# A change to a kernel

A Trainium2 kernel in raw Bass. Each change is traced through the code before it is run; then its result is given, and at the end why.

## The inputs

From the reference program:

~~~python
kernel_name = 'mk_flamingo_gated_d2_seqx_r4_42fb79'
~~~

The reference program's inputs, by name, type and shape:

~~~text
x: float32 [32, 128, 256]
ctx_1024: float32 [32, 128, 256]
fside_BxS2_0: float32 [32, 128]
g_xattn: float32 [2]
g_ffn: float32 [2]
L0_xattn_w_q: float32 [256, 256]
L0_xattn_b_q: float32 [256]
L0_xattn_w_k: float32 [256, 256]
L0_xattn_b_k: float32 [256]
L0_xattn_w_v: float32 [256, 256]
L0_xattn_b_v: float32 [256]
L0_xattn_w_o: float32 [256, 256]
L0_xattn_b_o: float32 [256]
L0_ffn_gamma: float32 [256]
L0_ffn_beta: float32 [256]
L0_ffn_Wg: float32 [8, 256]
L0_ffn_bg: float32 [8]
L0_ffn_W1: float32 [8, 1024, 256]
L0_ffn_b1: float32 [8, 1024]
L0_ffn_W2: float32 [8, 256, 1024]
L0_ffn_b2: float32 [8, 256]
L1_xattn_Wq: float32 [256, 256]
L1_xattn_Wk: float32 [256, 256]
L1_xattn_Wv: float32 [256, 256]
L1_xattn_Wo: float32 [256, 256]
L1_ffn_slot_query: float32 [1, 16, 256]
L1_ffn_d_Wq: float32 [256, 256]
L1_ffn_d_Wk: float32 [256, 256]
L1_ffn_d_Wv: float32 [256, 256]
L1_ffn_d_Wo: float32 [256, 256]
L1_ffn_d_bq: float32 [256]
L1_ffn_d_bk: float32 [256]
L1_ffn_d_bv: float32 [256]
L1_ffn_d_bo: float32 [256]
L1_ffn_c_Wq: float32 [256, 256]
L1_ffn_c_Wk: float32 [256, 256]
L1_ffn_c_Wv: float32 [256, 256]
L1_ffn_c_Wo: float32 [256, 256]
L1_ffn_c_bq: float32 [256]
L1_ffn_c_bk: float32 [256]
L1_ffn_c_bv: float32 [256]
L1_ffn_c_bo: float32 [256]
L1_ffn_e_ln_g: float32 [16, 256]
L1_ffn_e_ln_b: float32 [16, 256]
L1_ffn_e_W1: float32 [16, 256, 1024]
L1_ffn_e_b1: float32 [16, 1024]
L1_ffn_e_Wg: float32 [16, 256, 1024]
L1_ffn_e_bg: float32 [16, 1024]
L1_ffn_e_W2: float32 [16, 1024, 256]
L1_ffn_e_b2: float32 [16, 256]
~~~

## The kernel

This version passes the check below. Parts that the changes do not touch are left out, as marked.

~~~python
import itertools
from contextlib import ExitStack
import numpy as np
import concourse.bass as bass
from concourse import mybir
ALU = mybir.AluOpType
ACT = mybir.ActivationFunctionType
AX = mybir.AxisListType.X
F32 = mybir.dt.float32
I32 = mybir.dt.int32
U32 = mybir.dt.uint32
F32R = mybir.dt.float32r
BF16 = mybir.dt.bfloat16
P = 128
B, D, H = 32, 256, 16
DH = D // H
C = D // P
HC = H // C
G = 4
E0, F0 = 8, 1024
E1, F1, NS = 16, 1024, 16
# ... lines 22 to 28 stand in the diff
DUMP = E0 * ROWS_EACH
ARENA = 33776
# ... lines 31 to 37 stand in the diff
class Track:
    def __init__(self, sem, steps, items, base=0):
        self.sem, self.steps, self.items, self.base = sem, steps, items, base
    def at(self, item, step):
        if isinstance(item, int):
            item = min(item, self.items - 1)
        return item * len(self.steps) + (self.steps.index(step) + 1 + self.base)
def build(nc, a, out):
    ctx = ExitStack()
    with ctx:
        def sb(name, shape, dt=F32):
            return ctx.enter_context(nc.sbuf_tensor(name, shape, dt))
        def sem(name):
            return ctx.enter_context(nc.semaphore(name))
# ... lines 52 to 54 left out
        w_sb = sb("w_sb", [P, len(WEIGHTS), C, D])
# ... lines 56 to 60 left out
        gates = sb("gates", [P, 4])
        tg = sb("tg", [P, 4])
        qcol = sb("qcol", [P, 3, C])
# ... lines 64 to 68 left out
        bvm = sb("bvm", [P, C, 2])
        pick = sb("pick", [P, 4, P], BF16)
        ident_b = sb("ident_b", [P, P], BF16)
# ... lines 72 to 77 stand in the diff
        slot_f = sb("slot_f", [P, 2, B])
        slot_i = sb("slot_i", [P, 2, B], I32)
        next_row = sb("next_row", [P, E0])
# ... lines 81 to 85 left out
        arena_at = nc.sbuf_base
        arena = sb("arena", [P, ARENA])
        cv = {}
        at = 0
# ... lines 90 to 94 left out
        col = {n: col_sb[:, i] for i, n in enumerate(COLS)}
        place = [0]
        def carve(*shape):
            n = int(np.prod(shape))
            v = arena[:, place[0]:place[0] + n]
            place[0] += n
            if len(shape) > 1:
                names = [f"d{i}" for i in range(len(shape))]
                v = v.rearrange(f"p ({' '.join(names)}) -> p {' '.join(names)}", **dict(zip(names[1:], shape[1:])))
            return v
        def rounded(name, first, *shape):
            return nc.alloc_sbuf_tensor_at(name, [P, *shape], F32R, offset=arena_at + 4 * first)
        ctxT = carve(2, C, P)
# ... lines 108 to 110 left out
        kbd = carve(3, C, 2, P)
        pT = carve(G, 4 * P)
        vz = carve(3, H, 2, DH)
# ... lines 114 to 119 left out
        m2 = nc.alloc_sbuf_tensor_at("m2", [P, G, 8, 4], BF16, offset=arena_at + 4 * place[0])
# ... lines 121 to 142 left out
        place[0] = max(place[0], 13568)
# ... lines 144 to 151 left out
        place[0] = ring_end
        route_at = place[0]
# ... lines 154 to 167 left out
        shift2 = carve(E0)
        nblk = carve(E0)
# ... lines 170 to 175 stand in the diff
        dst = carve(E0)
        ucmp = carve(UNITS, E0)
        uprod = carve(UNITS, E0)
# ... lines 179 to 183 left out
        place[0] = 0
# ... lines 185 to 194 left out
        assert place[0] <= attention_end, place[0]
        place[0] = max(attention_used, 12224)
# ... lines 197 to 206 stand in the diff
        sc = carve(C, P)
        pn = carve(C, P)
        pnT = carve(C, P)
        mk = carve(C, HC, NS)
        smx = carve(2)
# ... lines 212 to 225 stand in the diff
        hT = carve(C, 4, P)
        us = carve(F1)
        gs = carve(F1)
# ... lines 229 to 232 left out
        mv1 = carve(2)
        rs1 = carve(2)
# ... lines 235 to 250 stand in the diff
        cpT = carve(2, 2 * C, P)
        cout = carve(2, 2, D)
# ... lines 253 to 255 left out
        psS = ctx.enter_context(nc.psum_tensor("psS", [P, 2, 512], F32))
        psT = ctx.enter_context(nc.psum_tensor("psT", [P, 2, 512], F32))
        ps = [psS[:, 0, :], psS[:, 1, :], psT[:, 0, :], psT[:, 1, :]]
# ... lines 259 to 275 left out
        def pipeline(eng, body, first=-2, last=B + 4, steady=(4, B - 2)):
# ... lines 277 to 280 left out
                body(2 * j + 1, 1)
            for k in range(steady[1], last):
# ... lines 283 to 289 stand in the diff
        ld_ring_sw = [sem(f"ld_ring_sw{i}") for i in range(RING)]
        ring_ready, first_hi = sem("ring_ready"), sem("first_hi")
# ... lines 292 to 305 left out
        def attention(L):
# ... lines 307 to 309 left out
            ld_ctx = [sem(n + "ld_ctx0"), sem(n + "ld_ctx1")]
            pre_p = track(n + "pre_p", "K V xT Q")
            s_p = track(n + "s_p", "h0 h1")
# ... lines 313 to 318 left out
            m_a = track(n + "m_a", "mT")
# ... lines 320 to 322 left out
            out_v = track(n + "out_v", "den att x")
# ... lines 324 to 333 left out
            else:
# ... lines 335 to 341 left out
                x2_p = track(n + "x2_p", "pT av")
                x2_a = track(n + "x2_a", "pT")
# ... lines 344 to 355 stand in the diff
                        sp.dma_start(w_sb[:, 4:].rearrange("p n c d -> p (n c d)"), a["weights"][:, 4 * C * D:])\
                            .then_inc(ld_w, 16)
                    if not A and 0 <= k < EARLY_SETS:
                        sp.dma_start(set_at(k).rearrange("p e f -> p (e f)"), a["wset"][k]).then_inc(ld_set[k], 16)
                    if not A and k == EARLY_SETS:
                        sp.dma_start(dead[:, 0:12 * P], a["slots"]).then_inc(ld_slots, 16)
# ... lines 362 to 370 stand in the diff
                    if valid(k + 3) and k + 3 >= 2:
                        i = k + 3
                        before(sp, pre_p.sem, pre_p.at(k + 1, "V"))
                        sp.dma_start(ctxT[:, i % 2].rearrange("p c t -> p (c t)"), a["ctxT"][i]).then_inc(ld_ctx[i % 2], 16)
                if not A:
                    for s in st_x:
                        sp.wait_ge(s, 8 * B)
            def tensor(pe):
                def scores(k, h):
                    if valid(k):
                        if h == 0:
                            pe.wait_ge(pre_a.sem, pre_a.at(k, "Q"))
                            before(pe, mx_v.sem, mx_v.at(k - 1, "h1"))
                        else:
# ... lines 385 to 392 stand in the diff
                            pe.wait_ge(m_a.sem, m_a.at(k - 1, "mT"))
# ... lines 394 to 396 left out
                    for c in range(C):
                        if valid(k):
# ... lines 399 to 402 left out
                            if c == 1:
                                last.then_inc(s_p.sem, 1)
# ... lines 405 to 411 left out
                    if valid(k - 1):
                        for j in range(4):
                            for b in range(2):
                                p = slice(32 * (2 - 2 * h + b), 32 * (2 - 2 * h + b) + 32)
                                last = nc.tensor.matmul(psT[:, b, j * P:(j + 1) * P], pick[p, j, :], mT[p, :],
# ... lines 417 to 422 stand in the diff
                    scores(k, 0)
                    if valid(k - 2):
                        pe.wait_ge(av_a.sem, av_a.at(k - 2, "av"))
                        before(pe, out_v.sem, out_v.at(k - 3, "x"))
# ... lines 427 to 429 left out
                    if valid(k + 1):
                        pe.wait_ge(ld_ctx[(k + 1) % 2], dma_at(k + 1, (k + 1) % 2))
                        before(pe, m_a.sem, m_a.at(k - 1, "mT"))
                        before(pe, pre_a.sem, pre_a.at(k, "Q"))
# ... lines 434 to 437 left out
                        last.then_inc(pre_p.sem, 1)
# ... lines 439 to 441 left out
                        last.then_inc(pre_p.sem, 1)
# ... lines 443 to 473 left out
                        before(pe, rk_v.sem, rk_v.at(k - 4, "run") if valid(k - 4) else 0)
# ... lines 475 to 513 left out
                        before(pe, x2_a.sem, x2_a.at(k - 5, "pT"))
# ... lines 515 to 519 left out
                        pe.wait_ge(x2_a.sem, x2_a.at(k - 5, "pT"))
# ... lines 521 to 527 left out
                        before(pe, pre_a.sem, pre_a.at(k + 1, "Q"))
# ... lines 529 to 536 left out
                            before(pe, rk_v.sem, rk_v.at(k - 4, "run") if valid(k - 4) else 0)
# ... lines 538 to 545 left out
            def scalar(act):
                for k in steps:
# ... lines 548 to 584 left out
                        before(act, pre_p.sem, pre_p.at(k, "Q"))
                        nc.scalar.copy(xT.rearrange("p c t -> p (c t)"), ps[5][:, 0:D]).then_inc(pre_a.sem, 1)
                    if valid(k - 2):
                        act.wait_ge(o_p.sem, o_p.at(k - 2, "aT"))
                        before(act, o_p.sem, o_p.at(k - 3, "O"))
                        nc.scalar.copy(aT.rearrange("p c t -> p (c t)"), ps[7][:, 0:D]).then_inc(av_a.sem, 1)
                    if A and valid(k - 3):
                        act.wait_ge(rt_p.sem, rt_p.at(k - 3, "xnT"))
                        nc.scalar.copy(xnT.rearrange("p c t -> p (c t)"), ps[4][:, 0:D]).then_inc(rt_a.sem, 1)
                    if valid(k - 1):
                        act.wait_ge(st_p.sem, st_p.at(k - 1, "b"))
                        nc.scalar.activation(pT[:, 0:2, :], psT[:, :, :], ACT.Exp,
                                             bias=0.0 if A else fsT[:, k - 1:k]).then_inc(ex_a.sem, 1)
                    if not A and k == B + 4:
                        queries_out(act, 0, 6)
                    if not A and valid(k - 5):
                        act.wait_ge(x2_p.sem, x2_p.at(k - 5, "pT"))
                        before(act, x2_p.sem, x2_p.at(k - 6, "av"))
                        nc.scalar.copy(pnT.rearrange("p c t -> p (c t)"), ps[5][:, 0:D]).then_inc(x2_a.sem, 1)
                    if valid(k + 1):
                        act.wait_ge(pre_p.sem, pre_p.at(k + 1, "Q"))
# ... lines 606 to 610 left out
                    if valid(k):
                        act.wait_ge(m_p.sem, m_p.at(k, "mT"))
                        nc.scalar.copy(mT[:, :], ps[6][:, 0:P]).then_inc(m_a.sem, 1)
                    if not A and valid(k - 4):
                        act.wait_ge(x1_v.sem, x1_v.at(k - 4, "neg"))
                        before(act, x2_v.sem, x2_v.at(k - 5, "pn"))
                        for c in range(C):
# ... lines 618 to 624 stand in the diff
                        nc.vector.bn_stats(stat[:, 1, :], x_all[:, ln_i + 1]).then_inc(n2_v.sem, 1)
                    if A and valid(sl_i):
# ... lines 627 to 638 left out
                        nc.vector.scalar_tensor_tensor(out=rv, in0=cv["lnmul"], scalar=mv[:, 1, 1:2], in1=cv["lnadd"],
                                                       op0=ALU.mult, op1=ALU.add).then_inc(n2_v.sem, 1)
                    if not A and valid(sl_i):
                        dve.wait_ge(x1_a.sem, x1_a.at(sl_i, "e1"))
                        nc.vector.reciprocal(srz, sz).then_inc(x2_v.sem, 1)
                        dve.wait_ge(x2_v.sem, x2_v.at(sl_i, "rz"))
                        before(dve, x2_p.sem, x2_p.at(sl_i - 1, "pT"))
                        nc.vector.tensor_tensor(pn, sc, srz[:, :, None].to_broadcast([P, C, P]), ALU.mult)\
                            .then_inc(x2_v.sem, 1)
                    if valid(cur):
                        dve.wait_ge(s_p.sem, s_p.at(k, "h0"))
# ... lines 650 to 652 left out
                    if not A and valid(ln_i):
                        dve.wait_ge(out_v.sem, out_v.at(ln_i, "x"))
# ... lines 655 to 697 left out
                        dve.wait_ge(rk_v.sem, rk_v.at(sl_i, "run"))
# ... lines 699 to 712 left out
                        dve.wait_ge(s_p.sem, s_p.at(k, "h1"))
                        nc.vector.tensor_reduce(mx[:, 2:4, :], psS.rearrange("p b (j t) -> p b j t", j=4), AX, ALU.max,
                                                negate=True).then_inc(mx_v.sem, 1)
                        dve.wait_ge(mx_v.sem, mx_v.at(k, "h1"))
# ... lines 717 to 762 left out
                    if not A and valid(sl_i):
                        dve.wait_ge(x2_p.sem, x2_p.at(sl_i, "av"))
                        before(dve, x2_v.sem, x2_v.at(sl_i - 1, "sum"))
                        nc.vector.tensor_tensor(mk, ps[5][:, 0:D].rearrange("p (c h s) -> p c h s", c=C, h=HC),
                                                cv["mask8"][:, None, :, None].to_broadcast([P, C, HC, NS]),
                                                ALU.mult).then_inc(x2_v.sem, 1)
# ... lines 769 to 773 left out
                    if not A and valid(sl_i):
                        dve.wait_ge(x2_v.sem, x2_v.at(sl_i, "mask"))
                        nc.vector.tensor_reduce(oT_all[:, :, :, sl_i], mk.rearrange("p c h s -> p c s h"), AX,
                                                ALU.add).then_inc(x2_v.sem, 1)
# ... lines 778 to 784 left out
            def gpsimd(pool):
# ... lines 786 to 789 left out
                def gather(i):
                    before(pool, mix_v.sem, mix_v.at(i - 2, "y1"))
                    for c in range(2):
                        nc.gpsimd.indirect_dma_start(out=yg[:, i % 2, c, :], out_offset=None, in_=ys_dram[:, :],
                                                     in_offset=bass.IndirectOffsetOnAxis(
# ... lines 795 to 800 stand in the diff
                    if not A and valid(k + 3) and k >= -1:
                        gather(k + 3)
                    if A and valid(k - 3):
                        pool.wait_ge(n2_v.sem, n2_v.at(k - 3, "rv"))
                        before(pool, n2_v.sem, n2_v.at(k - 4, "shift"))
                        nc.gpsimd.tensor_tensor(rq, rv, mhalf[:, :].to_broadcast([P, 2]), ALU.pow).then_inc(n2_g.sem, 1)
# ... lines 807 to 839 left out
        def routing():
            def sync(sp):
                sp.wait_ge(a0_last["o"].sem, a0_last["o"].at(B - 1, "O"))
                sp.dma_start(b1_sb.rearrange("p e f -> p (e f)"), a["b1"].partition_broadcast(P)).then_inc(ld_b1, 16)
                sp.wait_ge(route_v.sem, route_v.at(0, "rows"))
                rows = nc.values_load_multi_w_load_instructions(next_i[0:1, 0:E0], engines=[sp.engine],
                                                                min_val=0, max_val=DUMP)[1]
                for e in range(E0):
                    sp.dma_start(xs_dram[bass.ds(rows[e], P), :], zero[:, :])\
                        .then_inc(tails, 16)
            def vector(dve):
# ... lines 851 to 854 left out
                dve.wait_ge(a0_last["run"].sem, a0_last["run"].at(B - 1, "run"))
# ... lines 856 to 883 left out
                tt(ex, top_val[:, :, :], top_val[:, :, 0, None].to_broadcast([P, B, E0]), ALU.subtract).then_inc(s, 1)
            def scalar(act):
                act.wait_ge(route_v.sem, route_v.at(0, "ex"))
                nc.scalar.activation(ex.rearrange("p b e -> p (b e)"), ex.rearrange("p b e -> p (b e)"), ACT.Exp)\
                    .then_inc(route_a, 1)
# ... lines 889 to 912 left out
                tt(wts[:, c, :], ex[:, :, c], rr2, ALU.mult)
# ... lines 914 to 919 stand in the diff
            x_a = track("m0_x_a", "hi off", UNITS)
            x_v = track("m0_x_v", "lo", UNITS)
            ge_a = track("m0_ge_a", "h0 h1", UNITS)
            tp_a = track("m0_tp_a", "a b", UNITS)
            b1_v = track("m0_b1_v", "h0 h1", UNITS)
# ... lines 925 to 931 left out
            def sync(sp):
                def first_row(j):
                    return sp.value_load(unit_s[0:1, j:j + 1], min_val=0, max_val=DUMP)
                def rows_in(j):
                    sp.dma_start(xs[:, j % 2, :], xs_dram[bass.ds(first_row(j), P), :]).then_inc(ld_xs[j % 2], 16)
                sp.wait_ge(route_v.sem, route_v.at(0, "unit_e"))
                for s in scat:
                    sp.wait_ge(s, 16 * B)
                sp.wait_ge(tails, 16 * E0)
                rows_in(0)
                rows_in(1)
                sp.dma_start(b2_sb.rearrange("p e d -> p (e d)"), a["b2"].partition_broadcast(P)).then_inc(ld_b2, 16)
                for j in range(UNITS + 1):
# ... lines 945 to 955 stand in the diff
                for e in range(RING, E0):
                    r = e % RING
                    units_done = pool.value_load(cend_i[0:1, e - RING:e - RING + 1], min_val=1, max_val=UNITS + 1)
# ... lines 959 to 1022 left out
            def scalar(act):
                for j in range(-1, UNITS + 1):
                    u = j % 2
                    if ok(j - 1):
                        for q, bank in ((0, 3), (1, 4)):
                            act.wait_ge(tp_p.sem, tp_p.at(j - 1, "ab"[q]))
                            before(act, dn_p.sem, dn_p.at(j - 2, "y") if j >= 2 else 0)
                            nc.scalar.copy(hT_hi[:, 4 * q:4 * q + 4, :], ps[bank][:, :]).then_inc(tp_a.sem, 1)
                    if ok(j):
                        for h in range(2):
                            act.wait_ge(b1_v.sem, b1_v.at(j, f"h{h}"))
                            v = hid[:, u, h * 512:(h + 1) * 512]
                            nc.scalar.activation(v, v, ACT.Gelu).then_inc(ge_a.sem, 1)
                    if ok(j + 1):
                        act.wait_ge(x_p.sem, x_p.at(j + 1, "x"))
                        before(act, up_p.sem, up_p.at(j - 1, "h1"))
                        for c in range(C):
                            last = nc.scalar.activation(xT_hi[:, 1 - u, c, :], ps[0][:, c * P:(c + 1) * P], ACT.Identity,
                                                        bias=col["beta"][:, c:c + 1], scale=col["gamma"][:, c:c + 1])
                        last.then_inc(x_a.sem, 1)
                        act.wait_ge(x_a.sem, x_a.at(j + 1, "hi"))
                        before(act, x_v.sem, x_v.at(j, "lo"))
                        for c in range(C):
                            last = nc.scalar.activation(xoff[:, c, :], xT_hi[:, 1 - u, c, :], ACT.Identity,
                                                        bias=nbeta[:, c:c + 1])
                        last.then_inc(x_a.sem, 1)
            def vector(dve):
# ... lines 1050 to 1055 stand in the diff
                    u = j % 2
                    if ok(j):
# ... lines 1058 to 1064 left out
                    if ok(j):
                        for h in range(2):
                            dve.wait_ge(up_p.sem, up_p.at(j, f"h{h}"))
                            before(dve, tp_p.sem, tp_p.at(j - 2, "ab"[h]))
                            nc.vector.tensor_tensor(hid[:, u, h * 512:(h + 1) * 512], ps[up_banks[u][h]][:, :],
                                                    b1_sb[:, bass.ds(es[j], 1), h * 512:(h + 1) * 512].rearrange("p o f -> p (o f)"),
                                                    ALU.add).then_inc(b1_v.sem, 1)
                    if ok(j + 1):
                        dve.wait_ge(x_a.sem, x_a.at(j + 1, "off"))
                        before(dve, up_p.sem, up_p.at(j - 1, "h1"))
                        for c in range(C):
                            last = nc.vector.scalar_tensor_tensor(out=xT_lo[:, 1 - u, c, :], in0=ps[0][:, c * P:(c + 1) * P],
# ... lines 1077 to 1082 stand in the diff
                            dve.wait_ge(ld_b2, 16)
                        before(dve, st_ys[1 - u], 16 * ((j - 1) // 2))
                        nc.vector.tensor_tensor(yb[:, 1 - u, :], ps[5][:, 0:D],
                                                b2_sb[:, bass.ds(es[j - 1], 1), :].rearrange("p o d -> p (o d)"), ALU.add)\
                            .then_inc(y_v.sem, 1)
# ... lines 1088 to 1144 stand in the diff
            T = E1 // 4
            FC = F1 // P
            pj = Track(e_p, ["o", "gb", "hT"], T)
# ... lines 1148 to 1152 left out
            kv_p, kv_a = track("m1_kv_p", "kv", T), track("m1_kv_a", "kv", T)
            ve2 = track("m1_v2", "m0 m1 tb y", T)
            m1_last.update(kv=kv_a, y=ve2)
            tile_pairs = [[i for i in range(EARLY_PAIRS, B // 2) if (i - EARLY_PAIRS) // 3 == t] for t in range(T)]
            def sync(sp):
                sp.wait_ge(a1_last["v"].sem, a1_last["v"].at(B - 1, "sum"))
                for n in range(EARLY_SETS + 1, 6 * T):
                    if n >= SETS:
                        sp.wait_ge(set_used, n - SETS + 1)
                    sp.dma_start(set_at(n).rearrange("p e f -> p (e f)"), a["wset"][n]).then_inc(ld_set[n % SETS], 16)
                for h in range(2):
                    sp.wait_ge(set_used, 5 * T - 1 + h)
                    b = slice(h * B // 2, (h + 1) * B // 2)
                    sp.dma_start(x_end[:, b], x_dram[b].rearrange("b p d -> p b d")).then_inc(ld_end[h], 16)
# ... lines 1167 to 1376 left out
        def combine():
            n = "c_"
            N = B // 2
            st_out = [sem(n + "st_out0"), sem(n + "st_out1")]
            s_p = track(n + "s_p", "s", N)
# ... lines 1382 to 1397 left out
            def sync(sp):
                for i in range(N):
                    sp.wait_ge(o_v.sem, o_v.at(i, "out"))
                    for b in range(2):
                        sp.dma_start(out[2 * i + b], cout[:, i % 2, b, :]).then_inc(st_out[i % 2], 16)
                for s in st_out:
                    sp.wait_ge(s, 16 * N)
# ... lines 1405 to 1431 left out
                        before(pe, t_a.sem, t_a.at(i - 2, "pT"))
# ... lines 1433 to 1442 left out
                        pe.wait_ge(t_a.sem, t_a.at(i - 1, "pT"))
# ... lines 1444 to 1451 left out
            def scalar(act):
                def values(q, half):
                    act.wait_ge(v_p.sem, v_p.at(q, "v"))
                    before(act, o_p.sem, o_p.at(2 * q - 3, "o"))
                    for j in (2 * half, 2 * half + 1):
                        nc.scalar.copy(cvo[:, q % 2, j].rearrange("p c d -> p (c d)"), ps[3 + j][:, :]).then_inc(v_a.sem, 1)
                values(0, 0)
                values(0, 1)
                for i in range(N + 1):
                    if ok(i - 1):
                        act.wait_ge(t_p.sem, t_p.at(i - 1, "pT"))
                        before(act, o_p.sem, o_p.at(i - 3, "o"))
                        nc.scalar.copy(cpT[:, (i - 1) % 2].rearrange("p c t -> p (c t)"), ps[2][:, :]).then_inc(t_a.sem, 1)
                    if ok(i):
                        act.wait_ge(s_v.sem, s_v.at(i, "sub"))
                        v = csc[:, i % 2].rearrange("p b d -> p (b d)")
                        nc.scalar.activation(v, v, ACT.Exp).then_inc(e_a.sem, 1)
                    if i % 2 == 1 and i < N - 1:
                        values((i + 1) // 2, 0)
                    if i % 2 == 0 and 2 <= i < N:
                        values(i // 2, 1)
            def vector(dve):
                for i in range(N + 2):
# ... lines 1475 to 1491 left out
                    if ok(i):
# ... lines 1493 to 1499 left out
                        before(dve, t_p.sem, t_p.at(i - 1, "pT"))
                        nc.vector.tensor_tensor(heads(cpn), heads(e), r[:, :, None].to_broadcast([P, 2 * H, NS]), ALU.mult)\
                            .then_inc(p_v.sem, 1)
            def gpsimd(pool):
                pool.wait_ge(m1_last["kv"].sem, m1_last["kv"].at(B // 8 - 1, "kv"))
                for i in range(N):
                    before(pool, s_p.sem, s_p.at(i - 2, "s"))
# ... lines 1507 to 1514 left out
        def setup():
            def sync(sp):
                sp.dma_start(x_all[:, 1], a["x"][0]).then_inc(ld_x[0], 16)
                sp.dma_start(x_all[:, 2], a["x"][1]).then_inc(ld_x[1], 16)
                for dst, src in ((const[:, :], a["const"]),
                                 (w_sb[:, 0:4].rearrange("p n c d -> p (n c d)"), a["weights"][:, 0:4 * C * D]),
                                 (col_sb[:, :, :].rearrange("p n c -> p (n c)"), a["cols"]),
                                 (wg_sb[:, :, :].rearrange("p c e -> p (c e)"), a["wg"]),
                                 (row_sb[:, :, :].rearrange("p n d -> p (n d)"), a["rows"].partition_broadcast(P)),
# ... lines 1524 to 1529 stand in the diff
                nc.vector.memset(zero[:, :], 0.0).then_inc(setup_v, 1)
# ... lines 1531 to 1548 left out
                    nc.vector.tensor_scalar(pick[:, j, :], ones[:, :], cv["pick"][:, j:j + 1], None, ALU.mult)
# ... lines 1550 to 1564 left out
            def tensor(pe):
                pe.wait_ge(setup_v, 3)
                pe.wait_ge(ld_const, 16 * 7)
                for c in range(C):
                    last = nc.tensor.matmul(ps[0][:, 0:D], pT[:, c, 0:P], w["o0"][:, c, :], start=c == 0, stop=c == C - 1)
                last.then_inc(setup_p, 1)
                for c in range(C):
                    last = nc.tensor.matmul(ps[1][:, 0:E0], pT[:, C + c, 0:P], wg_sb[:, c, :], start=c == 0, stop=c == C - 1)
                last.then_inc(setup_p, 1)
            def scalar(act):
                act.wait_ge(ld_const, 16 * 7)
                nc.scalar.activation(tg[:, :], gates[:, :], ACT.Tanh).then_inc(setup_a, 1)
            return sync, tensor, scalar, vector, None
        def run(*stages):
            with nc.Block() as block:
                of = [[s[n] for s in stages if s[n]] for n in range(5)]
                def chained(n):
                    def program(e):
                        for p in of[n]:
                            p(e)
                    return program
                if of[0]:
                    block.sync(chained(0))
                if of[1]:
                    block.tensor(chained(1))
                if of[2]:
                    block.scalar(chained(2))
                if of[3]:
                    block.vector(chained(3))
# ... lines 1594 to 1602 stand in the diff
        return m.reshape(-1, P, m.shape[-1]).transpose(1, 0, 2).reshape(P, -1)
# ... lines 1604 to 1613 left out
    const = np.concatenate([np.eye(P), t[:, None] < t[None, :], t[:, None] // DH == np.arange(HC),
                            np.broadcast_to(np.arange(E0), (P, E0)), np.broadcast_to(P * np.arange(B), (P, B)),
# ... lines 1616 to 1623 stand in the diff
    w12 = np.concatenate([
        f["L0_ffn_W1"].transpose(0, 2, 1).reshape(E0, C, P, F0).transpose(0, 2, 1, 3).reshape(E0, P, C * F0),
# ... lines 1626 to 1636 left out
    for t4 in range(E1 // 4):
        for m in (f[p + "e_W1"], f[p + "e_Wg"]):
            for c in range(C):
                sets.append(m[4 * t4:4 * t4 + 4, c * P:(c + 1) * P, :].transpose(1, 0, 2).reshape(P, -1))
# ... lines 1641 to 1652 stand in the diff
        "w12": w12, "b1": f["L0_ffn_b1"].reshape(1, -1), "b2": f["L0_ffn_b2"].reshape(1, -1),
    }
# ... lines 1655 to 1666 left out
~~~

## The check

Each version is built for the chip and then run in the instruction-level simulator with its race detector on. The run must end, and the outputs must be finite and agree with the reference within bounds. A version can fail by a data race, a semaphore race, a deadlock, NaN or inf, wrong values, a read of memory that it has not written, or a refusal by the build. The simulator fills memory that was never written with NaN and refuses most reads of bytes that still belong to an earlier tile.

## Change 1, to the kernel above

~~~diff
--- before.py
+++ after.py
@@ -22,7 +22,7 @@
 UNITS = 2 * B + E0 - 1
 RING = 2
 SETS = 6
-EARLY_SETS = 3
+EARLY_SETS = 4
 EARLY_PAIRS = 6
 TOKENS = B * P
 ROWS_EACH = TOKENS + P
@@ -31,7 +31,7 @@
 EPS = 1e-5
 QSCALE = 0.25
 CONSTS = {"ident": 128, "tri": 128, "mask8": 8, "iota8": 8, "thr": 32, "iotau": UNITS, "first": 8, "dsh": 8,
-          "parity": 2, "odd": 1, "pick": 4, "mask16": 16, "lnmul": 2, "lnadd": 2}
+          "parity": 2, "pick": 4, "part": 2, "mine": 8, "mask16": 16, "lnmul": 2, "lnadd": 2}
 WEIGHTS = ["q0", "k0", "v0", "o0", "q1", "k1", "v1", "o1", "dv", "do", "cq", "ck", "cv", "co"]
 ROWS = ["bo0", "dbv", "dbo", "cbo"]
 COLS = ["bq0", "bk0", "bv0", "dbq", "dbk", "cbq", "cbk", "cbv", "gamma", "beta"]
@@ -72,6 +72,9 @@
         both_rows = sb("both_rows", [P, P], F32R)
         before_r = sb("before_r", [P, P], F32R)
         fsT = sb("fsT", [P, B])
+        fs3 = sb("fs3", [P, B // 8, P], BF16)
+        mine = sb("mine", [P, 8], BF16)
+        qac = sb("qac", [P, C])
         top_val = sb("top_val", [P, B, 8])
         top_idx = sb("top_idx", [P, B, 2])
         idx8 = sb("idx8", [P, 8], U32)
@@ -170,6 +173,10 @@
         cend = carve(E0)
         assert place[0] <= ARENA, place[0]
         place[0] = route_at
+        fs_raw = carve(B // 8 * P)
+        fs_rest = carve(B // 8 * P)
+        fs_part = nc.alloc_sbuf_tensor_at("fs_part", [P, B // 8 * P], BF16, offset=arena_at + 4 * place[0])
+        place[0] = route_at
         cnt = carve(E0)
         cnt_w = carve(E0)
         blk = carve(E0, B)
@@ -197,10 +204,6 @@
         layer1_shared = place[0]
         wset = carve(EARLY_SETS, 4, F1)
         oT_all = carve(C, NS, B)
-        fourth = place[0]
-        fsr = rounded("fsr", place[0], B, P)
-        fs_both = fsr[:, :, :].bitcast(F32)
-        carve(B, P)
         fifth = place[0]
         yg = carve(2, 2, D)
         dVb = carve(2, D)
@@ -212,14 +215,7 @@
         snx = carve(2)
         sz = carve(2)
         srz = carve(2)
-        qa = carve(C, D)
-        qac = carve(C)
         assert place[0] <= fifth + 4 * F1 <= ARENA, (place[0], fifth)
-        prep_w = pT.rearrange("p g t -> p (g t)")[:, 0:2 * C * D].rearrange("p (n c d) -> p n c d", n=2, c=C)
-        fs_raw = wset[:, 0]
-        slotT = ctxT[:, 0, 0, 0:C * NS].rearrange("p (c s) -> p c s", c=C)
-        sqT = ctxT[:, 0, 1, 0:C * NS].rearrange("p (c s) -> p c s", c=C)
-        qbd = kbd[:, 0, :, 0, :].rearrange("p c (h s) -> p c h s", h=HC)
         place[0] = 0
         orow = carve(4, D)
         hrow = carve(D)
@@ -235,16 +231,23 @@
         sixth = place[0]
         assert sixth + 4 * F1 <= layer1_shared, (sixth, layer1_shared)
         def set_at(n):
-            at = [0, 0, 0, fourth, fifth, sixth][n % SETS]
-            return arena[:, at:at + 4 * F1].rearrange("p (e f) -> p e f", e=4) if n % SETS >= EARLY_SETS else wset[:, n % SETS]
+            if n % SETS < EARLY_SETS:
+                return wset[:, n % SETS]
+            at = fifth if n % SETS == EARLY_SETS else sixth
+            return arena[:, at:at + 4 * F1].rearrange("p (e f) -> p e f", e=4)
         dead = w_sb[:, 0:8].rearrange("p n c d -> p (n c d)")
         sel = dead[:, 0:4 * P].rearrange("p (t r) -> p t r", t=4)
+        prep_w = w_sb[:, 0:2]
+        slotT = dead[:, 2 * C * D:2 * C * D + C * NS].rearrange("p (c s) -> p c s", c=C)
+        sqT = dead[:, 2 * C * D + C * NS:2 * C * D + 2 * C * NS].rearrange("p (c s) -> p c s", c=C)
+        qbd = dead[:, 2 * C * D + 2 * C * NS:2 * C * D + 2 * C * NS + C * P].rearrange("p (c h s) -> p c h s", c=C, h=HC)
+        qa = w_sb[:, 3]
         small = dead[:, 4 * P:8 * P].rearrange("p (n d) -> p n d", n=2)
         bias1 = dead[:, 8 * P:12 * P]
         v2 = dead[:, 16 * P:32 * P].rearrange("p (c e s b) -> p c e s b", c=C, e=2, s=NS)
         x_end = wset[:, 0:2].rearrange("p n e f -> p (n e f)").rearrange("p (b d) -> p b d", b=B)
         cvo = wset[:, 2].rearrange("p e f -> p (e f)").rearrange("p (n j c d) -> p n j c d", n=2, j=4, c=C)
-        place[0] = fourth
+        place[0] = layer1_shared + 3 * 4 * F1
         ckb = carve(2, 2, C, HC, NS)
         csc = carve(2, 2, D)
         cpn = carve(2, D)
@@ -283,7 +286,10 @@
                 body(k, k % 2)
         def valid(i):
             return not isinstance(i, int) or 0 <= i < B
-        a0_last, a1_last, m1_last = {}, {}, {}
+        a0_last, a1_last, m0_last, m1_last = {}, {}, {}, {}
+        ld_prep, ld_set, ld_slots = sem("ld_prep"), [sem(f"ld_set{i}") for i in range(SETS)], sem("ld_slots")
+        prep_p, prep_v = sem("prep_p"), sem("prep_v")
+        ld_fs, fs_v = sem("ld_fs"), sem("fs_v")
         ld_end = [sem("ld_end0"), sem("ld_end1")]
         q_p, q_a = track("q_p", "q", B // 2), track("q_a", "q", B // 2)
         ld_ring = [sem(f"ld_ring{i}") for i in range(RING)]
@@ -344,12 +350,17 @@
                 x2_v = track(n + "x2_v", "rz pn mask sum")
                 st_x = [sem(n + "st_x0"), sem(n + "st_x1")]
                 end_g = track(n + "end_g", "x")
-                a1_last.update(v=x2_v, o=out_v, m=m_a, s=s_p)
+                a1_last.update(ctx=ld_ctx, v=x2_v, o=out_v, m=m_a, s=s_p)
             steps = range(-2, B + 4 if A else B + 5)
             def sync(sp):
-                for i in range(2):
+                for i in range(2 if A else 0):
                     sp.dma_start(ctxT[:, i].rearrange("p c t -> p (c t)"), a["ctxT"][i]).then_inc(ld_ctx[i], 16)
                 for k in steps:
+                    if A and k == B:
+                        sp.wait_ge(pre_p.sem, pre_p.at(B - 1, "Q"))
+                        for n_, name in enumerate(("dq", "dkT")):
+                            sp.dma_start(prep_w[:, n_].rearrange("p c d -> p (c d)"), a[name]).then_inc(ld_prep, 16)
+                        sp.dma_start(slotT, a["slotT"].rearrange("p (c s) -> p c s", c=C)).then_inc(ld_prep, 16)
                     if A and 0 <= k < RING:
                         sp.dma_start(ring_raw[:, k, :], a["w12"][k]).then_inc(ld_ring[k], 16)
                     if A and k == RING:
@@ -362,9 +373,6 @@
                     if not A and valid(k - 4):
                         sp.wait_ge(end_g.sem, end_g.at(k - 4, "x"))
                         sp.dma_start(x_dram[k - 4], x_all[:, k - 3]).then_inc(st_x[k % 2], 16)
-                    if not A and k == B:
-                        sp.wait_ge(s_p.sem, s_p.at(B - 1, "h1"))
-                        sp.dma_start(set_at(3).rearrange("p e f -> p (e f)"), a["wset"][3]).then_inc(ld_set[3], 16)
                     if A and valid(k + 4) and k + 4 >= 2:
                         before(sp, ln_v.sem, ln_v.at(k + 2, "stats"))
                         sp.dma_start(x_all[:, k + 5], a["x"][k + 4]).then_inc(ld_x[k % 2], 16)
@@ -385,8 +393,9 @@
                             pe.wait_ge(mx_v.sem, mx_v.at(k, "h0"))
                         if not A:
                             for b in range(2):
-                                p = slice(32 * (2 * h + b), 32 * (2 * h + b) + 2)
-                                nc.tensor.matmul(psS[:, b, :], both_rows[p, :], fsr[p, k, None, :].to_broadcast([2, 4, P]),
+                                p = slice(32 * (2 * h + b), 32 * (2 * h + b) + 32)
+                                nc.tensor.matmul(psS[:, b, :], mine[p, k % 8:k % 8 + 1].to_broadcast([32, P]),
+                                                 fs3[p, k // 8, None, :].to_broadcast([32, 4, P]),
                                                  start=True, stop=False, skip_group_check=True)
                     if valid(k - 1):
                         if h == 0:
@@ -417,6 +426,25 @@
                                                         start=False, stop=j == 3, skip_group_check=True)
                         last.then_inc(st_p.sem, 1)
                 for k in steps:
+                    if A and k == B + 2:
+                        pe.wait_ge(ld_prep, 48)
+                        for m in range(C):
+                            for c in range(C):
+                                last = nc.tensor.matmul(ps[2][:, m * NS:(m + 1) * NS], prep_w[:, 0, c, m * P:(m + 1) * P],
+                                                        slotT[:, c, :], start=c == 0, stop=c == C - 1)
+                        last.then_inc(prep_p, 1)
+                    if A and k == B + 3:
+                        pe.wait_ge(prep_v, 3)
+                        for c in range(C):
+                            for m in range(C):
+                                last = nc.tensor.matmul(ps[1][:, c * D + m * P:c * D + (m + 1) * P],
+                                                        prep_w[:, 1, m, c * P:(c + 1) * P],
+                                                        qbd[:, m, :, :].rearrange("p h s -> p (h s)"), start=True, stop=True)
+                        last.then_inc(prep_p, 1)
+                        for m in range(C):
+                            last = nc.tensor.matmul(ps[2][:, m:m + 1], qbd[:, m, :, :].rearrange("p h s -> p (h s)"),
+                                                    col["dbk"][:, m:m + 1], start=True, stop=True)
+                        last.then_inc(prep_p, 1)
                     if not A and k == B + 4:
                         pe.wait_ge(m_a.sem, m_a.at(B - 1, "mT"))
                         queries(pe, 0, 6)
@@ -618,7 +646,30 @@
                             nc.scalar.activation(sc[:, c, :], sc[:, c, :], ACT.Exp, bias=snx[:, c:c + 1],
                                                  accum_out=sz[:, c:c + 1]).then_inc(x1_a.sem, 1)
             def vector(dve):
+                if not A:
+                    nc.vector.memset(m2[:, :, :, :].rearrange("p g e j -> p (g e j)"), 0.0)
                 for k in steps:
+                    if A and k == 1:
+                        dve.wait_ge(ld_fs, 32)
+                        nc.vector.tensor_copy(mine[:, :], cv["mine"])
+                        nc.vector.tensor_copy(fs_part[:, :], fs_raw).then_inc(fs_v, 1)
+                        dve.wait_ge(fs_v, 1)
+                        nc.vector.scalar_tensor_tensor(out=fs_rest, in0=fs_part[:, :], scalar=cv["part"][:, 0:1], in1=fs_raw,
+                                                       op0=ALU.mult, op1=ALU.add).then_inc(fs_v, 1)
+                        dve.wait_ge(fs_v, 2)
+                        nc.vector.tensor_copy(fs_part[:, :], fs_rest).then_inc(fs_v, 1)
+                        dve.wait_ge(fs_v, 3)
+                        nc.vector.scalar_tensor_tensor(out=fs3[:, :, :].rearrange("p n t -> p (n t)"), in0=fs_part[:, :],
+                                                       scalar=cv["part"][:, 1:2], in1=fs_rest, op0=ALU.mult, op1=ALU.add)
+                    if A and k == B + 2:
+                        dve.wait_ge(prep_p, 1)
+                        for m in range(C):
+                            nc.vector.tensor_scalar(sqT[:, m, :], ps[2][:, m * NS:(m + 1) * NS], QSCALE, qcol[:, 1, m:m + 1],
+                                                    ALU.mult, ALU.add).then_inc(prep_v, 1)
+                        dve.wait_ge(prep_v, 2)
+                        nc.vector.tensor_tensor(qbd, sqT[:, :, None, :].to_broadcast([P, C, HC, NS]),
+                                                cv["mask8"][:, None, :, None].to_broadcast([P, C, HC, NS]), ALU.mult)\
+                            .then_inc(prep_v, 1)
                     cur, nxt, out_i, ln_i, rt_i, sl_i = k, k + 2, k - 2, k - 3, k - (3 if A else 4), k - (4 if A else 5)
                     if A and valid(ln_i):
                         dve.wait_ge(out_v.sem, out_v.at(ln_i, "x"))
@@ -795,6 +846,8 @@
                                                          ap=slot_i[:, c, i:i + 1].bitcast(U32), axis=0))\
                             .then_inc(ld_y[i % 2], 16)
                 if not A:
+                    for u in range(2):
+                        pool.wait_ge(m0_last["ys"][u], 16 * ((UNITS + 1 - u) // 2))
                     gather(0)
                     gather(1)
                 for k in steps:
@@ -914,6 +967,7 @@
         def moe0():
             ld_xs = [sem("ld_xs0"), sem("ld_xs1")]
             st_ys = [sem("st_ys0"), sem("st_ys1")]
+            m0_last["ys"] = st_ys
             x_p = track("m0_x_p", "x", UNITS)
             up_p = track("m0_up_p", "h0 h1", UNITS)
             tp_p = track("m0_tp_p", "a b", UNITS)
@@ -945,11 +999,14 @@
                     if ok(j + 2):
                         sp.wait_ge(x_p.sem, x_p.at(j, "x"))
                         rows_in(j + 2)
+                    if j == UNITS:
+                        sp.wait_ge(b1_v.sem, b1_v.at(UNITS - 1, "h1"))
+                        for i in range(2):
+                            sp.dma_start(ctxT[:, i].rearrange("p c t -> p (c t)"), a["ctxT"][i])\
+                                .then_inc(a1_last["ctx"][i], 16)
                     if ok(j - 1):
                         sp.wait_ge(y_v.sem, y_v.at(j - 1, "y"))
                         sp.dma_start(ys_dram[(j - 1) * P:j * P, :], yb[:, (j - 1) % 2, :]).then_inc(st_ys[(j - 1) % 2], 16)
-                for u in range(2):
-                    sp.wait_ge(st_ys[u], 16 * ((UNITS + 1 - u) // 2))
             def gpsimd(pool):
                 pool.sem_inc(dn_p.sem, dn_p.base)
                 pool.wait_ge(route_v.sem, route_v.at(0, "wait"))
@@ -1050,6 +1107,9 @@
                 def expert(j):
                     return nc.values_load_multi_w_load_instructions(unit_e[0:1, j:j + 1], engines=[dve.engine],
                                                                     min_val=0, max_val=E0 - 1)[1][0]
+                dve.wait_ge(prep_p, 3)
+                nc.vector.tensor_copy(qa.rearrange("p c d -> p (c d)"), ps[1][:, :])
+                nc.vector.tensor_copy(qac[:, :], ps[2][:, 0:C])
                 dve.wait_ge(ld_b1, 16)
                 es = {}
                 for j in range(-1, UNITS + 1):
@@ -1077,6 +1137,8 @@
                                                                   scalar=col["gamma"][:, c:c + 1], in1=xoff[:, c, :],
                                                                   op0=ALU.mult, op1=ALU.subtract)
                         last.then_inc(x_v.sem, 1)
+                    if j == UNITS:
+                        nc.vector.memset(vz[:, :, :, 1, :], 1.0)
                     if ok(j - 1):
                         dve.wait_ge(dn_p.sem, dn_p.at(j - 1, "y"))
                         if j == 1:
@@ -1088,57 +1150,6 @@
                     if j == 3:
                         slots_and_weights(dve)
             return sync, tensor, scalar, vector, gpsimd
-        ld_prep, ld_set, ld_slots = sem("ld_prep"), [sem(f"ld_set{i}") for i in range(SETS)], sem("ld_slots")
-        prep_p, prep_v = sem("prep_p"), sem("prep_v")
-        ld_fs, fs_hi = sem("ld_fs"), sem("fs_hi")
-        def prepare():
-            def sync(sp):
-                for n, name in enumerate(("dq", "dkT")):
-                    sp.dma_start(prep_w[:, n].rearrange("p c d -> p (c d)"), a[name]).then_inc(ld_prep, 16)
-                sp.dma_start(slotT, a["slotT"].rearrange("p (c s) -> p c s", c=C)).then_inc(ld_prep, 16)
-                sp.dma_start(fs_raw.rearrange("p e f -> p (e f)"), a["fside"].partition_broadcast(P)).then_inc(ld_fs, 16)
-                sp.dma_start(fsT[:, :], a["fsideT"]).then_inc(ld_fs, 16)
-            def tensor(pe):
-                pe.wait_ge(ld_prep, 48)
-                for m in range(C):
-                    for c in range(C):
-                        last = nc.tensor.matmul(ps[0][:, m * NS:(m + 1) * NS], prep_w[:, 0, c, m * P:(m + 1) * P],
-                                                slotT[:, c, :], start=c == 0, stop=c == C - 1)
-                last.then_inc(prep_p, 1)
-                pe.wait_ge(prep_v, 3)
-                for c in range(C):
-                    for m in range(C):
-                        last = nc.tensor.matmul(ps[1][:, c * D + m * P:c * D + (m + 1) * P],
-                                                prep_w[:, 1, m, c * P:(c + 1) * P],
-                                                qbd[:, m, :, :].rearrange("p h s -> p (h s)"), start=True, stop=True)
-                last.then_inc(prep_p, 1)
-                for m in range(C):
-                    last = nc.tensor.matmul(ps[2][:, m:m + 1], qbd[:, m, :, :].rearrange("p h s -> p (h s)"),
-                                            col["dbk"][:, m:m + 1], start=True, stop=True)
-                last.then_inc(prep_p, 1)
-            def scalar(act):
-                act.wait_ge(ld_fs, 32)
-                nc.scalar.copy(fsr.rearrange("p b t -> p (b t)"), fs_raw.rearrange("p e f -> p (e f)")).then_inc(fs_hi, 1)
-            def vector(dve):
-                nc.vector.memset(vz[:, :, :, 1, :], 1.0)
-                nc.vector.memset(m2[:, :, :, :].rearrange("p g e j -> p (g e j)"), 0.0)
-                dve.wait_ge(prep_p, 1)
-                for m in range(C):
-                    nc.vector.tensor_scalar(sqT[:, m, :], ps[0][:, m * NS:(m + 1) * NS], QSCALE, qcol[:, 1, m:m + 1],
-                                            ALU.mult, ALU.add).then_inc(prep_v, 1)
-                dve.wait_ge(prep_v, 2)
-                nc.vector.tensor_tensor(qbd, sqT[:, :, None, :].to_broadcast([P, C, HC, NS]),
-                                        cv["mask8"][:, None, :, None].to_broadcast([P, C, HC, NS]), ALU.mult)\
-                    .then_inc(prep_v, 1)
-                dve.wait_ge(prep_p, 3)
-                nc.vector.tensor_copy(qa.rearrange("p c d -> p (c d)"), ps[1][:, :])
-                nc.vector.tensor_copy(qac, ps[2][:, 0:C])
-                dve.wait_ge(fs_hi, 1)
-                dve.wait_ge(ld_fs, 32)
-                nc.vector.scalar_tensor_tensor(out=fsr.rearrange("p b t -> p (b t)"), in0=fs_both.rearrange("p b t -> p (b t)"),
-                                               scalar=cv["odd"], in1=fs_raw.rearrange("p e f -> p (e f)"),
-                                               op0=ALU.mult, op1=ALU.add)
-            return sync, tensor, scalar, vector, None
         def moe1():
             e_p, e_a, e_v, e_g = sem("m1_p"), sem("m1_a"), sem("m1_v"), sem("m1_g")
             set_used = sem("m1_set_used")
@@ -1524,6 +1535,8 @@
                                  (bg_sb[:, :], a["bg"].partition_broadcast(P)),
                                  (gates[:, :], a["gates"].partition_broadcast(P))):
                     sp.dma_start(dst, src).then_inc(ld_const, 16)
+                sp.dma_start(fs_raw, a["fside"]).then_inc(ld_fs, 16)
+                sp.dma_start(fsT[:, :], a["fsideT"]).then_inc(ld_fs, 16)
                 sp.wait_ge(setup_v, 1)
                 sp.dma_start(xs_dram[DUMP:DUMP + P, :], zero[:, :]).then_inc(zeroed, 16)
             def vector(dve):
@@ -1594,9 +1607,7 @@
                 if of[4]:
                     block.gpsimd(chained(4))
         run(setup())
-        run(attention(0), routing(), moe0())
-        run(prepare())
-        run(attention(1), moe1(), combine())
+        run(attention(0), routing(), moe0(), attention(1), moe1(), combine())
 def arrange(i):
     f = {k: np.ascontiguousarray(v) for k, v in i.items()}
     def chunks(m):
@@ -1616,8 +1627,8 @@
                             np.broadcast_to(np.arange(UNITS), (P, UNITS)),
                             np.broadcast_to(ROWS_EACH * np.arange(E0), (P, E0)),
                             np.broadcast_to([ROWS_EACH] * (E0 - 1) + [DUMP], (P, E0)),
-                            (t[:, None] // DH) % 2 == np.arange(2), -(t[:, None] % 2),
-                            (t[:, None] % 32 < 12) & (t[:, None] % 4 == np.arange(4)),
+                            (t[:, None] // DH) % 2 == np.arange(2),                             (t[:, None] % 32 < 12) & (t[:, None] % 4 == np.arange(4)),
+                            np.where(t[:, None] % 32 % 3 > np.arange(2), -1, 0), t[:, None] % 32 // 3 == np.arange(8),
                             t[:, None] // DH == np.arange(2 * HC) % HC,
                             np.broadcast_to([1.0, 1.0 + EPS], (P, 2)), np.broadcast_to([EPS, EPS * EPS], (P, 2))],
                            axis=1).astype(np.float32)
@@ -1641,12 +1652,15 @@
         for q in range(2):
             m = f[p + "e_W2"][4 * t4:4 * t4 + 4, 512 * q:512 * (q + 1), :].reshape(4, 4, P, D)
             sets.append(m.transpose(2, 0, 1, 3).reshape(P, -1))
+    fside = np.zeros((4, 32, B // 8, P), np.float32)
+    fside[:, 0:24] = np.repeat(f["fside_BxS2_0"].reshape(B // 8, 8, P).transpose(1, 0, 2), 3, axis=0)
+    fside = fside.reshape(P, -1)
     s = {
         "dq": chunks(f[p + "d_Wq"]), "dkT": chunks(f[p + "d_Wk"].T),
         "slotT": f[p + "slot_query"][0].T.reshape(C, P, NS).transpose(1, 0, 2).reshape(P, -1),
         "slots": slots, "wset": np.stack(sets),
         "x": f["x"], "ctxT": f["ctx_1024"].reshape(B, P, C, P).transpose(0, 3, 2, 1).reshape(B, P, C * P),
-        "fside": f["fside_BxS2_0"].reshape(1, -1), "fsideT": f["fside_BxS2_0"].T, "gates": np.concatenate([f["g_xattn"], f["g_ffn"]]).reshape(1, 4),
+        "fside": fside, "fsideT": f["fside_BxS2_0"].T, "gates": np.concatenate([f["g_xattn"], f["g_ffn"]]).reshape(1, 4),
         "weights": np.concatenate([chunks(m) for m in squares], axis=1),
         "rows": np.stack(rows).reshape(1, -1), "cols": np.stack(cols).reshape(-1, P).T,
         "wg": chunks(f["L0_ffn_Wg"].T), "bg": f["L0_ffn_bg"].reshape(1, E0), "const": const,
~~~

### Trace

1. Hunks, in order.
- `EARLY_SETS` goes from 3 to 4.
- `CONSTS` drops `odd` and adds `part` and `mine`.
- New buffers are `fs3`, `mine` and `qac`; `fs_raw`, `fs_rest` and `fs_part` overlay `route_at`.
- `fsr` and the `fourth` slot go. `prep_w`, `slotT`, `sqT`, `qbd` and `qa` move into `w_sb[:, 0:4]`, and `set_at` and the combine base change.
- Preparation (`ld_prep`, `prep_p`, `prep_v`, ps[1], ps[2]) moves into attention(0) at k = B to B+3.
- The layer-1 ctx loads and the `vz` memset move into moe0; the `m2` memset moves into attention(1).
- The set-3 load at `k == B` is deleted.
- The bias matmul becomes bf16 with K = 32.
- The `st_ys` waits move from sync to the pool queue before `gather(0)`.
- Three blocks become one, and `arrange` builds a new `fside`.

2. Constants. The order is `parity, pick, part, mine, mask16` in both `CONSTS` and `arrange`. `part` is (P, 2) and `mine` is (P, 8), so the widths agree.

3. Does the three-way bf16 split give the right rows?
- For p%32%3 = 0, `part` is (0, 0), so `fs3` = bf16(raw).
- For 1 it is (-1, 0): `fs_rest` = raw - hi, rounded.
- For 2 it is (-1, -1): the second remainder.
- `fside[:, 0:24]` repeats each of 8 rows three times, and `mine` selects p%32//3 == k%8. For k = 13 that is column 5, rows 15 to 17, block `k // 8` = 1, which holds batch 8+5.
- Rows 24 to 31 are loaded as zeros and selected by none.
- Each dependent DVE step has its `fs_v` wait at 1, 2 and 3. The sum is correct.

4. Is the new bias matmul legal? The slice `32 * (2 * h + b)` starts at 0, 32, 64 or 96, which suits the row tiles. Both operands are bf16 in SBUF and the output is 512 fp32 columns in one bank. The zero-step stationary is within the column-step range the Trainium skill gives for fast weight load. No fault is visible.

5. Preparation overlays. `prep_w` takes q0 and k0. `slotT`, `sqT` and `qbd` take dead columns 1024 to 1343, inside v0 (1024 to 1535). Could layer 0 still read these weights? `sp.wait_ge(pre_p.sem, pre_p.at(B - 1, "Q"))` is the last step of the last item, after K and V, so that closes. `qa` occupies o0 and is written by DVE after it has finished layer 0, whose output work follows the O matmuls.

6. Preparation counts.
- Three DMAs give `ld_prep` 48.
- PE raises `prep_p` to 1 at B+2. DVE raises `prep_v` to 2 with two scalars, then 3 with `qbd`. PE waits for 3 at B+3 and raises `prep_p` to 3.
- ps[2] is rewritten only after `prep_v` 3, so DVE has read it.
- moe0's DVE waits for `prep_p` 3 before copying ps[1] and ps[2]. moe0's later PE up-projection lines are left out, as are any routing matmuls; no overwrite can be shown.

7. Block barriers removed: what replaces them?
- `gather(0)` reads `slot_i`, written by DVE at j == 3. The pool now waits for every `st_ys`; its last DMA follows `y_v` at UNITS-1, later on DVE than those writes. This orders `slot_i` and `ys_dram`.
- `m0_last` and `a1_last` are filled when `run`'s arguments are evaluated, before any engine program is emitted.
- The ctx load waits for the last `b1_v`. Which moe0 buffer lies under `ctxT` is left out.
- SP can begin the layer-1 sets while the last `yb` store is reading. The address of `yb` is left out, so an overlap stays possible but unproved.

8. Arena. Old `fifth` was `layer1_shared` + 12288 + 1024 + 4096. New `fifth` is `layer1_shared` + 16384 + 1024, the same place. After it, 514 floats (`qa`, `qac`) are gone. Outside the arena about 1 KiB is added; the full SBUF total cannot be formed because allocations are left out.

9. Set loading, with SETS = 6 and T = 4, hence sets 0 to 23. Does every set still have a producer?
- Before: attention(1) loaded k = 0, 1, 2; the deleted lines loaded set 3 at `k == B`; moe1 ran `range(EARLY_SETS + 1, 6 * T)` = 4 to 23. All 24 were covered.
- After: `if not A and 0 <= k < EARLY_SETS` loads 0, 1, 2, 3. The moe1 line is in no hunk, so the same `range(EARLY_SETS + 1, 6 * T)` now begins at 5.
- Set 4 has no load among these. `k == EARLY_SETS` loads `a["slots"]` on `ld_slots`, not a set.

10. Could an unseen line supply set 4? The left-out parts are unchanged, and the passing version already loaded it in the moe1 sync loop. Every attention sync line around the set loads is visible in the diff or listing. moe0's hunk adds only ctx loads. No replacement is printed.

11. Follow moe1 by hand.
- SP issues n = 5 without a wait, since 5 < 6. It issues 6 after `set_used` 1, 7 after 2, 8 after 3 and 9 after 4.
- For n = 10 it executes `sp.wait_ge(set_used, n - SETS + 1)`, which needs 5: sets 0 to 4 must be used.
- Slot 4's semaphore `ld_set[4]` receives its first 16 only from n = 10. The consumer of set 4 has no earlier increment to wait for, so it stops while SP waits for it to finish.
- The consuming lines are left out, but the load protocol makes `ld_set[n % SETS]` their signal. Even by count, slot 4 now receives loads 10, 16 and 22 (48) instead of 4, 10, 16 and 22 (64).

12. Would a missing wait turn this into a stale read of slot 4 instead? The passing version loaded slot 4 by DMA during moe1, so its consumer needs the DMA signal to be free of a race. The circular wait is the supported reading.

13. Other places.
- `set_at(4)` is at `fifth` and `set_at(5)` at `sixth`, consistent with the new branch.
- Combine starts at wset[3]. Slot 3's last use is n = 21, and the pool's start is held by the final `kv`.

14. Ranking. The possible `yb` overlap rests on unseen addresses and would be met earlier. The missing load of set 4 rests on printed lines and holds on every schedule. The forecast is that moe1 stops at set 4, with SP held at n = 10 and the set's consumer held on `ld_set[4]`: a deadlock.

Verdict before the run: it deadlocks (chance of passing: 4 in 100).

### Result

The version deadlocked.

~~~text
DeadlockException: Deadlock detected!
simulate(): machine quiescent with 61 timeline(s) still parked — deadlock:
  core 0 I-1743: parked on SemWait { wait: SyncWait { sync_type: semaphore, id: 213, ant_name: Some("m1_set_used"), wait_mode: sem_ge_imm, wait_value: Some(5), wait_reg: None }, receive_overhead_ns: 0 }
  core 0 I-21669: parked on SemWait { wait: SyncWait { sync_type: semaphore, id: 117, ant_name: Some("ld_set4"), wait_mode: sem_ge_imm, wait_value: Some(16), wait_reg: None }, receive_overhead_ns: 29 }
  core 0 I-26093: parked on SemWait { wait: SyncWait { sync_type: semaphore, id: 214, ant_name: Some("m1_p2"), wait_mode: sem_ge_imm, wait_value: Some(6), wait_reg: None }, receive_overhead_ns: 8 }
[cut]
~~~

## Trying a fix

Steps 9 to 11 found this: the range starting at `EARLY_SETS + 1` omits set 4. I-1743 is SP at n = 10, needing `m1_set_used` 5; I-21669 needs `ld_set4` 16, which only that held load would give. The printed message is cut; `m1_p2` at 6 likely waits downstream.

~~~diff
--- before.py
+++ after.py
@@ -1168,5 +1168,5 @@
             def sync(sp):
                 sp.wait_ge(a1_last["v"].sem, a1_last["v"].at(B - 1, "sum"))
-                for n in range(EARLY_SETS + 1, 6 * T):
+                for n in range(EARLY_SETS, 6 * T):
                     if n >= SETS:
                         sp.wait_ge(set_used, n - SETS + 1)
~~~

Attention(1) loads sets 0 to 3 and the range now covers 4 to 23, so slot 4 gets loads 4, 10, 16 and 22, a count of 64. Set 4 lands at the old `fifth` address behind the same wait as in the passing version, and no space is added. The remaining risk is a fault later in moe1 or combine, or wrong values from the new bias or preparation, which the deadlock kept from being compared. Chance of passing: 88 in 100.

The patched version passed the check.

The pass confirms that set 4 was the missing load and that every later wait is met; the patched version was not run on a chip. The patch cures the fault: it adds a load, drops no part of the change and shows no second place to mend. The change's other hunks were not tested alone.

## Why change 1 failed

The rule comes from the code: the increments that a semaphore wait counts must be able to happen without that wait having passed. Earlier, the `+ 1` in moe1's range was right because the load of `set_at(3)` at `k == B` supplied set 3, the one index between the sets below `EARLY_SETS` = 3 and the range that begins at 4. A chip would hang too (not run); the Trainium skill's page on debugging hangs lists unsatisfiable semaphore waits as a cause.

The trace in hindsight. The forecast was right, by the right cause. Step 9 decided it, by recounting which sets each loop loads, and step 11 turned the gap into the cycle; both hold.

Steps 11 and 12 inferred the consumer's wait, whose lines are left out, from the load protocol; the message bears them out against a stale read. Steps 6 and 7 left open the reuse of ps[1] and ps[2], the bytes under `ctxT`, and an overlap of early set loads with the last `yb` store. The patched version keeps all those lines, so the check reports no fault there; for a chip this settles nothing.

To carry over. When a change moves the bound between preloaded and later-loaded weight sets, or deletes a load between them, list every set index with the line that loads it, and check the first increment of each slot's semaphore.
